# A change to a kernel

A Trainium2 kernel in raw Bass for eight cores. Each change is traced through the code before it is run; then its result is given, and at the end why.

## The inputs

From the reference program:

~~~python
kernel_name = 'mk_hybrid_d1_jaxref_1024_0c121e'
~~~

The reference program's inputs, by name, type and shape, before any split over the cores:

~~~text
L0_attn_a_x: float32 [8, 4096, 1024]
L0_attn_a_Wq: float32 [2048, 1024]
L0_attn_a_Wkv_down: float32 [64, 1024]
L0_attn_a_Wk_up: float32 [2048, 64]
L0_attn_a_Wv_up: float32 [2048, 64]
L0_attn_a_Wo: float32 [1024, 2048]
L0_attn_b_W_A: float32 [1024, 1024]
L0_attn_b_W_B: float32 [1024, 1024]
L0_attn_b_W_C: float32 [1024, 1024]
L0_ffn_signatures_raw: float32 [64, 1024]
L0_ffn_knot_values: float32 [8]
L0_ffn_temperature: float32 [1]
L0_ffn_compress_w1: float32 [1024, 256]
L0_ffn_compress_b1: float32 [256]
L0_ffn_compress_w2: float32 [256, 2]
L0_ffn_compress_b2: float32 [2]
L0_ffn_spline_w1: float32 [64, 2, 16]
L0_ffn_spline_b1: float32 [64, 16]
L0_ffn_spline_w2: float32 [64, 16, 1]
L0_ffn_spline_b2: float32 [64, 1]
L0_ffn_directions: float32 [64, 1024]
L0_ffn_norm_gamma: float32 [1024]
L0_ffn_norm_beta: float32 [1024]
L0_ffn_output_scale: float32 [1]
~~~

## The kernel

This version passes the check below. Parts that the changes do not touch are left out, as marked.

~~~python
import numpy as np
from contextlib import ExitStack
import concourse.bass as bass
import concourse.mybir as mybir
from concourse.bass_utils import run_bass_kernel_spmd
F32 = mybir.dt.float32
BF16 = mybir.dt.bfloat16
AF = mybir.ActivationFunctionType
ALU = mybir.AluOpType
AX = mybir.AxisListType
T = 4096
D = 1024
# ... lines 13 to 15 left out
SEMS = (
    "ar_ld at_e at_oc at_ov at_pv at_s bd_g bd_p bd_r bd_v cn_g cp_p cp_v cst_pool cst_sp ct_ld "
    "cw_ld cw_p di_ld di_p fb_p fb_v gb_ld ge_a h0_g isq_v ks_ld0 ks_ld1 ks_ld2 ks_ld3 ks_ld4 ks_p "
# ... lines 19 to 26 left out
def build_nc():
    nc = bass.Bass("TRN2", target_bir_lowering=False)
    I = {}
    def inp(name, shape, dt=F32):
        I[name] = nc.dram_tensor(name, shape, dt, kind="ExternalInput").ap()
# ... lines 32 to 44 left out
    xout = nc.dram_tensor("xout", [T, D], F32, kind="ExternalOutput").ap()
    xres = nc.dram_tensor("xres", [T, D], F32, kind="Internal").ap()
    def dscr(name, shape, dt):
        return nc.dram_tensor(name, shape, dt, kind="Internal").ap()
# ... lines 49 to 53 left out
    with ExitStack() as stack:
# ... lines 55 to 73 left out
        isg2 = isig[:, 6:7]
        isg4 = isig[:, 7:8]
        uf = [sbt(f"uf{w}", [128, 8]) for w in range(3)]
        spv = sbt("spv", [128, 16])
        negC = sbt("negC", [128, 32])
        lmx = sbt("lmx", [128, 16])
        epsv = sbt("epsv", [128, 1])
        halfv = sbt("halfv", [128, 32])
        mhalfv = sbt("mhalfv", [128, 2])
        onesq = sbt("onesq", [128, 128])
        indab = sbt("indab", [128, 256], BF16)
        bn6 = sbt("bn6", [128, 48])
        mvb = sbt("mvb", [128, 64])
        mvv = mvb.rearrange("p (i s) -> p i s", s=2)
        rsd = sbt("rsd", [128, 32])
        nbs = sbt("nbs", [128, 32])
        s1A, ssA, m2A, veA, rsA, nbA = [sbt(f"lnA{i}", [128, 2]) for i in range(6)]
        s1B, ssB, m2B, veB, rsB, muB = [sbt(f"lnB{i}", [128, 2]) for i in range(6)]
        s1C, ssC, m2C, veC, rsC, nbC = [sbt(f"lnC{i}", [128, 2]) for i in range(6)]
        cps = sbt("cps", [128, 4])
        cpt = sbt("cpt", [128, 4])
        tcl = sbt("tcl", [128, 16])
        tcc = sbt("tcc", [128, 16])
        sga = isig[:, 4:5]
        sba = isig[:, 5:6]
        gts = sbt("gts", [128, 16])
        eqs = sbt("eqs", [128, 16])
        ohc = sbt("ohc", [128, 16])
        ohl = sbt("ohl", [128, 16])
        mxs = sbt("mxs", [128, 4])
        pcs = sbt("pcs", [128, 128])
        prd = sbt("prd", [128, 128])
        oh_b = sbt("oh_b", [128, 128], BF16)
        ohT = sbt("ohT", [64, 256], BF16)
        hm1 = sbt("hm1", [128, 32])
        hm2 = sbt("hm2", [128, 32])
        mgs = sbt("mgs", [128, 4])
        mag = sbt("mag", [128, 2])
        BIG1 = sbt("BIG1", [128, 32768], BF16)
        BIG2 = sbt("BIG2", [128, 32768], BF16)
        WA = sbt("WA", [128, 16384], BF16)
        SCR = sbt("SCR", [128, 6144])
        SCB = sbt("SCB", [128, 8192], BF16)
        psA = pst("psA", [128, 2048])
        psB = pst("psB", [128, 2048])
        psA_b = psA.bitcast(BF16)
        psB_b = psB.bitcast(BF16)
        S = {n: stack.enter_context(nc.semaphore(n)) for n in SEMS}
        def f8(ap):
            return ap.rearrange("p (f n) -> p f n", f=8)
        def dram8(ap):
            return ap.rearrange("(c p) n -> p c n", p=128)
        xn = BIG1[:, 0:8 * T]
# ... lines 127 to 132 stand in the diff
            for dst, src in (
                (onesr_f[:], I["onesr"]), (w8_f[:], I["w8"]), (cj_t[:], I["cj"]),
                (cb1_c[:], I["cb1c"]), (cb2_t[:], I["cb2"]),
                (srow[0:1, 0:8], I["knots"]), (srow[0:1, 8:9], I["temp"]),
                (srow[0:1, 9:10], I["osc"]), (SUF[0:64, 3072:4096], I["sraw"]),
            ):
                y.dma_start(out=dst, in_=src).then_inc(S["cst_sp"], 16)
        def pool_setup_loads(g):
            g.dma_start(out=idn_b[:], in_=I["idn"]).then_inc(S["cst_pool"], 16)
            g.dma_start(out=spl_b[:], in_=I["spl"]).then_inc(S["cst_pool"], 16)
            g.dma_start(out=cw2_b[:].rearrange("p (c n) -> p c n", c=2),
                        in_=I["cw2"].rearrange("(c p) n -> p c n", p=128)).then_inc(S["cst_pool"], 16)
            g.dma_start(out=SUB[0:64, 2048:2056], in_=I["ind8"]).then_inc(S["cst_pool"], 16)
        def pool_setup(g):
            g.memset(epsv[:], 1e-5).then_inc(S["cn_g"], 1)
            g.memset(halfv[:], 0.5).then_inc(S["cn_g"], 1)
# ... lines 149 to 162 stand in the diff
            g.tensor_copy(SUB[64:72, 0:D], SUF[0:8, 2048:3072]).then_inc(S["set_g"], 1)
            g.wait_ge(S["set_g"], 2)
        def dve_setup(v):
            sv = S["set_v"]
            v.wait_ge(S["cst_sp"], 16 * N_CST_SP)
            v.tensor_tensor(srow[0:1, 16:23], srow[0:1, 1:8], srow[0:1, 0:7], ALU.subtract).then_inc(sv, 1)
            v.tensor_scalar_add(srow[0:1, 26:27], srow[0:1, 8:9], 1e-6).then_inc(sv, 1)
            v.wait_ge(sv, 2)
            v.reciprocal(srow[0:1, 24:25], srow[0:1, 26:27]).then_inc(sv, 1)
            v.tensor_copy(srow[0:1, 23:24], srow[0:1, 0:1]).then_inc(sv, 1)
            v.tensor_copy(srow[0:1, 25:26], srow[0:1, 9:10]).then_inc(sv, 1)
            v.wait_ge(S["set_p"], 1)
            v.tensor_copy(dkn[:, 0:8], psB[:, 1536:1544]).then_inc(sv, 1)
            v.tensor_copy(itemp[:], psB[:, 1544:1545]).then_inc(sv, 1)
            v.tensor_copy(oscb[:], psB[:, 1545:1546]).then_inc(sv, 1)
            v.wait_ge(sv, 7)
            v.tensor_scalar_mul(thsc[:], itemp[:], 0.5).then_inc(sv, 1)
            sraw = SUF[0:64, 3072:4096]
            v.tensor_single_scalar(SUF[0:64, 0:D], sraw, 0.3, ALU.is_gt).then_inc(sv, 1)
            v.tensor_single_scalar(SUF[0:64, 1024:2048], sraw, -0.3, ALU.is_lt).then_inc(sv, 1)
            v.wait_ge(sv, 11)
            v.tensor_tensor(SUF[0:64, 2048:3072], SUF[0:64, 0:D], SUF[0:64, 1024:2048],
                            ALU.subtract).then_inc(sv, 1)
            v.wait_ge(sv, 12)
            v.wait_ge(S["set_p"], 2)
            v.tensor_single_scalar(SUF[0:8, 0:D], psB[0:8, 0:1024], 0.0, ALU.is_gt).then_inc(sv, 1)
            v.tensor_single_scalar(SUF[0:8, 1024:2048], psB[0:8, 0:1024], 0.0, ALU.is_lt).then_inc(sv, 1)
            v.wait_ge(sv, 14)
            v.tensor_tensor(SUF[0:8, 2048:3072], SUF[0:8, 0:D], SUF[0:8, 1024:2048],
                            ALU.subtract).then_inc(sv, 1)
            for fc in range(8):
                v.wait_ge(S["set_p"], 3 + fc)
                v.tensor_copy(sigsT[:, fc * 72:(fc + 1) * 72], psB_b[:, 3072:3144]).then_inc(sv, 1)
        def pe_setup(t):
            t.wait_ge(S["set_v"], 5)
            t.matmul(psB[:, 1536:1546], onesr_f[:], srow[0:1, 16:26], start=True, stop=True).then_inc(S["set_p"], 1)
            t.wait_ge(S["set_g"], 1)
            t.wait_ge(S["cst_pool"], 16 * N_CST_POOL)
            for n in range(2):
                ins = t.matmul(psB[0:8, n * 512:(n + 1) * 512], SUB[0:64, 2048:2056],
                               SUB[0:64, n * 512:(n + 1) * 512], start=True, stop=True)
            ins.then_inc(S["set_p"], 1)
            t.wait_ge(S["set_g"], 2)
            t.wait_ge(S["set_v"], 15)
            for fc in range(8):
                if fc:
                    t.wait_ge(S["set_v"], 15 + fc)
                t.transpose(psB_b[:, 3072:3136], SUB[0:64, fc * 128:(fc + 1) * 128], idn_b[0:64, 0:64])
                t.transpose(psB_b[:, 3136:3144], SUB[64:72, fc * 128:(fc + 1) * 128],
                            idn_b[64:72, 64:72]).then_inc(S["set_p"], 1)
        NT = T // 128
        NXB = 5
        PROJ = {6: 0, 7: 1, 8: 2, 9: 3, 10: 4, 12: 5, 14: 6, 16: 7}
        WQ_STEP = {2: (0, 1), 3: (2, 3), 4: (4, 5), 5: (6, 7)}
        qTp = BIG2[:, 0:4 * T]
# ... lines 218 to 225 stand in the diff
        wvn = WA[:, 15360:16384]
        wkn = BIG2[:, 14336:15360]
        sqb = SCR.bitcast(BF16)[:, 10240:11264]
        def XT(i):
            return SCR[:, (i % NXB) * 1024:(i % NXB + 1) * 1024]
        def XNT(i):
            return SCB[:, (i % 4) * 1024:(i % 4 + 1) * 1024]
        def TP(i):
            return psA_b[:, (i % 2) * 1024:(i % 2 + 1) * 1024]
        def pr_bank(g):
            return psA[:, 1024 + (g % 2) * 512:1536 + (g % 2) * 512]
        def pr_dst(nb, c):
            if c == 0:
                return latT[:, nb * 512:(nb + 1) * 512]
            return qTp[:, (4 * nb + c - 1) * 512:(4 * nb + c) * 512]
        def sp_front(y):
            for i in range(NT):
                if i >= NXB:
                    y.wait_ge(S["l1_ap"], i - NXB + 1)
                y.dma_start(out=XT(i), in_=I["x"][i * 128:(i + 1) * 128, :]).then_inc(S[f"xn_ld{i % NXB}"], 16)
        def pool_front_loads(g):
            g.dma_start(out=wkn.rearrange("p (c n) -> p c n", c=16),
                        in_=I["wku"].rearrange("(c p) n -> p c n", p=128)).then_inc(S["wk_ld"], 16)
            for q in range(4):
                g.dma_start(out=WQN[:, q * 4096:(q + 1) * 4096].rearrange("p (c n) -> p c n", c=4),
                            in_=I["wq"].rearrange("(c p) n -> p c n", p=128)[:, q * 4:(q + 1) * 4, :]
                            ).then_inc(S[f"wq_ld{q}"], 16)
            for d in range(2):
                g.dma_start(out=WQPv[:, :, 512 + d * 64:576 + d * 64],
                            in_=dram8(I["wkvT"])).then_inc(S["kv_ld"], 16)
            g.dma_start(out=wvn.rearrange("p (c n) -> p c n", c=16),
                        in_=I["wvu"].rearrange("(c p) n -> p c n", p=128)).then_inc(S["wv_ld"], 16)
        def pool_front(g):
            g.wait_ge(S["wq_p"], 8)
            g.dma_start(out=WQN.rearrange("p (c n) -> p c n", c=16),
                        in_=I["woT"].rearrange("(c p) n -> p c n", p=128)).then_inc(S["wo_w"], 16)
            for nb in range(8):
                for c in range(5):
                    n = 5 * nb + c
                    if c in (0, 2, 4):
                        g.wait_ge(S["pr_v"], 3 * nb + c // 2 + 1)
                    else:
                        g.wait_ge(S["pr_a"], 2 * nb + (c + 1) // 2)
                    if n >= 2:
                        g.wait_ge(S["bd_p"], n - 1)
                    sl = pr_dst(nb, c)
                    g.tensor_tensor(sqb[:, (n % 2) * 512:(n % 2 + 1) * 512], sl, sl, ALU.mult).then_inc(S["bd_g"], 1)
            g.wait_ge(S["pr_p"], 40)
            g.memset(ub[0], 0.03125).then_inc(S["sp_i"], 1)
            g.memset(ub[1], 0.03125).then_inc(S["sp_i"], 1)
            g.dma_start(out=f8(WN[0]), in_=dram8(I["wa"])).then_inc(S["sn_ld0"], 16)
            g.dma_start(out=f8(WN[1]), in_=dram8(I["waT"])).then_inc(S["t1_ld"], 16)
            g.dma_start(out=f8(WN[2]), in_=dram8(I["wb"])).then_inc(S["sn_ld1"], 16)
            g.wait_ge(S["fb_p"], 8)
# ... lines 280 to 292 left out
        def dve_nbias(v, j):
            v.wait_ge(S["l1_r"], 2 * j + 2)
            v.scalar_tensor_tensor(nbs[:, 2 * j:2 * j + 2], mvv[:, 2 * j:2 * j + 2, 0], -1.0,
                                   rsd[:, 2 * j:2 * j + 2], ALU.mult, ALU.mult).then_inc(S["l1_nb"], 1)
# ... lines 297 to 320 left out
                    ins = t.transpose(TP(i)[:, fc * 128:(fc + 1) * 128], XNT(i)[:, fc * 128:(fc + 1) * 128], idn_b[:])
                ins.then_inc(S["l1_tp"], 1)
        def pe_wqp(t, h):
            if h == 0:
                t.wait_ge(S["wk_ld"], 16)
                t.wait_ge(S["set_v"], 23)
            if h % 2 == 0:
                t.wait_ge(S[f"wq_ld{h // 2}"], 16)
            if h:
                t.wait_ge(S["wq_a"], h)
            for mc in range(8):
                for dc in range(2):
                    c = 2 * h + dc
                    ins = t.matmul(psB[:, 1536 + mc * 64:1600 + mc * 64],
                                   WQN[:, c * 1024 + mc * 128:c * 1024 + (mc + 1) * 128],
                                   wkn[:, c * 64:(c + 1) * 64], start=(dc == 0), stop=(dc == 1))
            ins.then_inc(S["wq_p"], 1)
        def act_wqp(s, h):
            s.wait_ge(S["wq_p"], h + 1)
            s.copy(WQPv[:, :, h * 64:(h + 1) * 64],
                   psB[:, 1536:2048].rearrange("p (c m) -> p c m", c=8)).then_inc(S["wq_a"], 1)
        def wait_pr_free(e, g):
            nb, c = divmod(g, 5)
            if c in (0, 2, 4):
                e.wait_ge(S["pr_v"], 3 * nb + c // 2 + 1)
            else:
                e.wait_ge(S["pr_a"], 2 * nb + (c + 1) // 2)
        def pe_proj(t, nb):
            if nb == 0:
                t.wait_ge(S["wq_a"], 8)
                t.wait_ge(S["kv_ld"], 32)
                t.wait_ge(S["set_v"], 23)
            t.wait_ge(S["l1_te"], 4 * nb + 4)
            for c in range(5):
                g = 5 * nb + c
                m0 = 512 if c == 0 else (c - 1) * 128
                if g >= 2:
                    wait_pr_free(t, g - 2)
                for kc in range(8):
                    ins = t.matmul(pr_bank(g), WQP[:, kc * 640 + m0:kc * 640 + m0 + 128],
                                   xn[:, kc * T + nb * 512:kc * T + (nb + 1) * 512],
                                   start=(kc == 0), stop=(kc == 7))
                ins.then_inc(S["pr_p"], 1)
                if c == 1:
                    t.wait_ge(S["pr_v"], 3 * nb + 1)
                    if nb:
                        t.wait_ge(S["lt_v"], nb)
                    for k in range(4):
                        o = nb * 512 + k * 128
                        ins = t.transpose(psB_b[:, 2048 + k * 64:2112 + k * 64], latT[0:64, o:o + 128], idn_b[0:64, 0:64])
                    ins.then_inc(S["lt_p"], 1)
                if c >= 2:
                    pe_bound(t, 5 * nb + c - 2)
            pe_bound(t, 5 * nb + 3)
# ... lines 375 to 381 stand in the diff
            for a in range(1 if n % 5 == 0 else 2):
                ins = t.matmul(psB[:, a * 512:(a + 1) * 512], indab[:, a * 128:(a + 1) * 128],
                               sqb[:, (n % 2) * 512:(n % 2 + 1) * 512], start=True, stop=True)
            ins.then_inc(S["bd_p"], 1)
        def dve_bound(v, n):
            nb, c = divmod(n, 5)
            v.wait_ge(S["bd_p"], n + 1)
            if c == 0:
                v.reduce_max(lmx[:, nb:nb + 1], psB[:, 0:512], axis=AX.X).then_inc(S["bd_v"], 1)
            else:
                v.reduce_max(negC[:, nb * 4 + c - 1:nb * 4 + c], psB[:, 0:1024], axis=AX.X).then_inc(S["bd_v"], 1)
        def dve_pev(v, nb, c):
            g = 5 * nb + c
            v.wait_ge(S["pr_p"], g + 1)
            v.tensor_copy(pr_dst(nb, c), pr_bank(g)).then_inc(S["pr_v"], 1)
        def dve_proj(v, nb):
# ... lines 398 to 405 stand in the diff
            dve_bound(v, 5 * nb + 1)
            dve_pev(v, nb, 4)
            for c in range(2, 5):
                dve_bound(v, 5 * nb + c)
        def act_proj(s, nb):
            for c in (1, 3):
                g = 5 * nb + c
                s.wait_ge(S["pr_p"], g + 1)
                s.copy(pr_dst(nb, c), pr_bank(g)).then_inc(S["pr_a"], 1)
        def pe_front(t):
            for j in range(17):
                if j < 16:
                    pe_tr(t, j)
                for h in WQ_STEP.get(j, ()):
                    pe_wqp(t, h)
                if j in PROJ:
                    pe_proj(t, PROJ[j])
        def dve_front(v):
            for j in range(18):
                if j < 16:
                    dve_stats(v, j)
                if 1 <= j < 17:
                    dve_nbias(v, j - 1)
                if j - 1 in PROJ:
                    dve_proj(v, PROJ[j - 1])
            v.wait_ge(S["bd_v"], 40)
            v.reduce_max(lmx[:, 8:9], lmx[:, 0:8], axis=AX.X).then_inc(S["bd_v"], 1)
            v.wait_ge(S["bd_v"], 41)
            v.tensor_scalar(negC[:], negC[:], lmx[:, 8:9], None, ALU.mult).then_inc(S["bd_v"], 1)
# ... lines 435 to 441 stand in the diff
                if 1 <= j < 17:
                    act_apply(s, j - 1)
                if j >= 2:
                    act_tev(s, j - 2)
                for h in WQ_STEP.get(j - 2, ()):
                    act_wqp(s, h)
                if j - 1 in PROJ:
                    act_proj(s, PROJ[j - 1])
        NKT = T // 128
# ... lines 451 to 457 stand in the diff
        VB = BIG1[:, 28672:29696]
        JK = [BIG1[:, 29696:30720], WA[:, 10240:11264]]
        ub = [BIG1[:, 30720:31744], BIG1[:, 31744:32768], WA[:, 15360:16384]]
        OC = SCR[:, 4096:5120]
        ORC = SCR[:, 5120:6144]
        FB = psB[:, 1024:2048]
        FB_b = psB_b[:, 2048:4096]
        SLOTS_SP = [(k, w) for w in range(3) for k in range(NIT)]
        NSLOT = len(SLOTS_SP)
        A_AT, A_STEP = 20, 22
        SIG_AT = 254
        BC_AT = [264 + 31 * k for k in range(NIT)] + [626 + 30 * k for k in range(NIT)]
        XP = [WN[0], WN[1], SCR.bitcast(BF16)[:, 0:8192], SCB[:, 0:8192]]
        NLEV = 8
        NUNIT = 24 * NLEV - 8
        POW_ST = {3: m16_d, 4: m32_d, 5: m64_d, 6: m128_d, 7: m256_d}
        def item_tiles(kind, a):
            if kind in "gn":
                return 1
            return 2 if kind == "v" or (kind == "u" and a % 24 >= 16) else 4
        def items():
            out = [(1 + 2 * g, "v", g, 0) for g in range(8)]
            free, u, bc, g1 = 17, 0, 0, False
            def put(n, kind, a, h=0):
                out.append((n, kind, a, h))
                return n + item_tiles(kind, a)
            sums = 0
# ... lines 485 to 491 stand in the diff
                    free = put(put(n, "s", k, 0), "s", k, 1)
                elif n < SIG_AT:
                    if u < 24 and n >= A_AT + A_STEP and (n + 4 - A_AT) // A_STEP == k:
                        free = put(n, "u", u)
                        u += 1
                    else:
                        free = n + 1
                elif not g1:
                    free = put(n, "g", 0)
                    g1 = True
                    free += 6
                elif bc < 2 * NIT and n >= BC_AT[bc]:
                    free = put(put(n, "s", NIT + bc, 0), "s", NIT + bc, 1)
                    bc += 1
                elif bc == NIT and ("g", 1) not in [(i[1], i[2]) for i in out] and n >= BC_AT[NIT - 1] + 16:
                    free = put(n, "g", 1)
                elif u < NUNIT:
                    if u % 24 == 0 and free == out[-1][0] + item_tiles(*out[-1][1:3]) and out[-1][1] == "u":
                        n += 2
                    free = put(n, "u", u)
# ... lines 512 to 530 stand in the diff
        def lev_out(l):
            return (XP[2], XP[3]) if l % 2 == 0 else (XP[0], XP[1])
        def fb(x):
            return FB[:, (x % 2) * 512:(x % 2 + 1) * 512]
        def pe_item(t, x, q):
            kind, a, h = IT[x][1:]
            if q == 0 and x >= 2:
                t.wait_ge(S["fb_v"], x - 1)
            if kind == "v":
                hp, n = divmod(a, 2)
                hd, dc = divmod(q, 2)
                c = 2 * (2 * hp + hd) + dc
                if x == 0 and q == 0:
                    t.wait_ge(S["wo_w"], 16)
                    t.wait_ge(S["wv_ld"], 16)
                ins = t.matmul(fb(x)[hd * 64:(hd + 1) * 64, :], wvn[:, c * 64:(c + 1) * 64],
                               WQN[:, c * 1024 + n * 512:c * 1024 + (n + 1) * 512], start=(dc == 0), stop=(dc == 1))
                last = q == 3
            elif kind == "s":
                k, w = SLOTS_SP[a]
                if q == 0 and h == 0:
                    if k == 0:
                        t.wait_ge(S[f"sn_ld{w}"], 16)
                        t.wait_ge(S["sp_i"], w + 1)
                    else:
                        t.wait_ge(S[f"sp_u{w}"], k)
                ins = t.matmul(fb(x), ub[w][:, q * 128:(q + 1) * 128], WSP[w][:, q * 1024 + h * 512:q * 1024 + (h + 1) * 512],
                               start=(q == 0), stop=(q == 7))
                last = q == 7
# ... lines 560 to 565 stand in the diff
                if q == 0:
                    if a == 0:
                        t.wait_ge(S["t1_ld"], 16)
                    elif r == 0:
                        t.wait_ge(S["fb_v"], X_OF["u", a - 1, 0] + 1)
                if r < 16:
                    hh, mc = divmod(r, 8)
                    nat, tr = lev_in(l)
                    ins = t.matmul(fb(x), nat[:, q * 1024 + mc * 128:q * 1024 + (mc + 1) * 128],
                                   tr[:, q * 1024 + hh * 512:q * 1024 + (hh + 1) * 512], start=(q == 0), stop=(q == 7))
                else:
                    b = r - 16
                    ins = t.transpose(FB_b[:, (x % 2) * 1024 + q * 128:(x % 2) * 1024 + (q + 1) * 128],
                                      lev_out(l)[1][:, q * 1024 + b * 128:q * 1024 + (b + 1) * 128], idn_b[:])
                last = q == 7
            if last:
                ins.then_inc(S["fb_p"], 1)
            return last
        def pe_attn(t):
            t.wait_ge(S["pr_v"], 24)
            t.wait_ge(S["pr_a"], 16)
            t.wait_ge(S["lt_v"], 8)
            t.wait_ge(S["l1_te"], 32)
            def emit_QK(n):
                s, kt = divmod(n, NKT)
                if n >= 2:
                    t.wait_ge(S["at_e"], n - 1)
                for a in range(2):
                    ins = t.matmul(psA[:, (n % 2) * 1024 + a * 512:(n % 2) * 1024 + (a + 1) * 512],
                                   latT[a * 64:(a + 1) * 64, kt * 128:(kt + 1) * 128],
                                   qTp[a * 64:(a + 1) * 64, s * 512:(s + 1) * 512], start=True, stop=True)
                ins.then_inc(S["at_s"], 1)
            def emit_PV(n):
                s, kt = divmod(n, NKT)
                t.wait_ge(S["at_e"], n + 1)
# ... lines 601 to 609 stand in the diff
            for n in range(NTL + 12):
                if n + 2 < NTL:
                    emit_QK(n + 2)
                if n in IT_OF:
                    x, q = IT_OF[n], 0
                if x is not None:
                    for _ in range(4 if IT[x][1] == "u" and IT[x][2] % 24 >= 16 else 2):
                        if x is not None and pe_item(t, x, q):
                            x = None
                        q += 1
                if n < NTL:
                    emit_PV(n)
        def act_attn(s):
            s.wait_ge(S["bd_v"], 42)
            s.activation(negC[:], negC[:], AF.Ln, bias=epsv[:]).then_inc(S["bd_r"], 1)
            s.wait_ge(S["bd_r"], 1)
            s.activation(negC[:], negC[:], AF.Exp, scale=0.5).then_inc(S["bd_r"], 1)
            s.wait_ge(S["bd_v"], 43)
            s.wait_ge(S["pr_p"], 40)
# ... lines 629 to 635 stand in the diff
            for i in range(NSLOT):
                k, w = SLOTS_SP[i]
                if k < NIT - 1:
                    g.wait_ge(S["sp_j"], jn(i) + 1)
                    g.tensor_tensor(spv[:, 8 + w:9 + w], spv[:, w:w + 1], mhalfv[:, 0:1], ALU.pow).then_inc(S["sp_rn"], 1)
                else:
                    if w == 1:
                        g.wait_ge(S["fb_p"], X_OF["s", i, 1] + 1)
                        g.wait_ge(S["sp_j"], jn(i))
                        g.dma_start(out=f8(WN[2]), in_=dram8(I["wc"])).then_inc(S["sn_ld2"], 16)
                    if w < 2:
                        g.wait_ge(S["fb_v"], X_OF["g", w, 0] + 1)
                        g.tensor_tensor(isig[:, w:w + 1], isig[:, w:w + 1], halfv[:, 0:1], ALU.pow).then_inc(S["sg_g"], 1)
            g.wait_ge(S["at_pv"], 16 * NKT)
            g.dma_start(out=f8(WBT), in_=dram8(I["wbT"])).then_inc(S["wb_ld"], 16)
            g.wait_ge(S["sp_j"], jn(NSLOT))
            g.dma_start(out=dirs_b, in_=I["dirs"]).then_inc(S["di_ld"], 16)
        def jn(n):
            return sum(9 if k < NIT - 1 else 1 for k, w in SLOTS_SP[:n])
        def rn_count(n):
            return sum(1 for k, w in SLOTS_SP[:n + 1] if k < NIT - 1)
        def dve_out(v, s):
            v.wait_ge(S["at_pv"], NKT * (s + 1))
            if s:
# ... lines 660 to 676 stand in the diff
            if kind == "v":
                v.tensor_copy(WVO[:, a * 512:(a + 1) * 512], fb(x)).then_inc(S["fb_v"], 1)
            elif kind == "s":
                w = SLOTS_SP[a][1]
                if a:
                    v.wait_ge(S["sp_j"], jn(a))
                v.tensor_copy(VB[:, h * 512:(h + 1) * 512], fb(x)).then_inc(S["fb_v"], 1)
                if h:
# ... lines 685 to 690 stand in the diff
                v.wait_ge(S["sg_v"], a + 1)
                v.tensor_tensor(isig[:, a:a + 1], fb(x)[:, 0:1], spv[:, 12 + a:13 + a], ALU.mult).then_inc(S["fb_v"], 1)
            else:
                l, r = divmod(a, 24)
                if r == 0 and l >= 5:
                    v.wait_ge(S["pw_st"], 16 * (l - 4))
                if r < 16:
                    hh, mc = divmod(r, 8)
                    dst = lev_out(l)[1][:, mc * 1024 + hh * 512:mc * 1024 + (hh + 1) * 512]
                    if l == 1:
                        if r == 0:
                            v.wait_ge(S["isq_v"], 2)
                        v.tensor_scalar(dst, fb(x), isg4, None, ALU.mult).then_inc(S["fb_v"], 1)
                    else:
                        v.tensor_copy(dst, fb(x)).then_inc(S["fb_v"], 1)
                else:
                    b = r - 16
                    v.tensor_copy(lev_out(l)[0][:, b * 1024:(b + 1) * 1024],
                                  FB_b[:, (x % 2) * 1024:(x % 2 + 1) * 1024]).then_inc(S["fb_v"], 1)
        def dve_spec_dot(v, i, c):
            k, w = SLOTS_SP[i]
            q = jn(i) + 1 + c
            v.wait_ge(S["sp_j"], q - 1)
            v.scalar_tensor_tensor(JK[q % 2], WSP[w][:, c * 1024:(c + 1) * 1024], 1.0, VB, ALU.mult, ALU.mult,
                                   accum_out=uf[w][:, c:c + 1]).then_inc(S["sp_j"], 1)
        def dve_spec_u(v, i):
            k, w = SLOTS_SP[i]
            if k < NIT - 1:
                v.wait_ge(S["sp_j"], jn(i + 1))
                v.wait_ge(S["sp_rn"], rn_count(i))
                v.tensor_scalar(ub[w].rearrange("p (c m) -> p c m", c=8),
                                uf[w][:, 0:8].unsqueeze(2).to_broadcast([128, 8, 128]),
                                spv[:, 8 + w:9 + w], None, ALU.mult).then_inc(S[f"sp_u{w}"], 1)
            else:
                v.wait_ge(S[f"sp_u{w}"], NIT - 1)
                ubv = ub[w].rearrange("p (c m) -> p c m", c=8)[:, :, 0]
                v.scalar_tensor_tensor(uf[w][:, 0:8], ubv, 1.0, ubv, ALU.mult, ALU.mult,
                                       accum_out=spv[:, 4 + w:5 + w]).then_inc(S["sp_uu"], 1)
        def dve_scales(v, w):
            iv = S["isq_v"]
            v.wait_ge(S["sg_g"], w + 1)
            if w == 0:
                v.tensor_tensor(isg2, isig[:, 0:1], isig[:, 0:1], ALU.mult).then_inc(iv, 1)
                v.wait_ge(iv, 1)
                v.tensor_tensor(isg4, isg2, isg2, ALU.mult).then_inc(iv, 1)
                v.reciprocal(sga, isig[:, 0:1]).then_inc(iv, 1)
            else:
                v.wait_ge(iv, 3)
                v.tensor_tensor(sba, sga, isig[:, 1:2], ALU.mult).then_inc(iv, 1)
        def dve_attn(v):
            for n in range(NTL + 24):
                if n and n % NKT == 0 and n <= NTL:
                    dve_out(v, n // NKT - 1)
                if n in E_OF:
                    dve_item(v, E_OF[n])
                if n in N_OF:
                    dve_norm(v, *N_OF[n])
# ... lines 748 to 753 left out
        def sp_attn(y):
            for k, l in enumerate(sorted(POW_ST)):
                y.wait_ge(S["fb_v"], X_OF["u", 24 * l + 15, 0] + 1)
# ... lines 757 to 759 left out
        def pe_sigma_c(t):
            t.wait_ge(S["sp_uu"], 3)
            t.wait_ge(S["fb_v"], NX)
            t.matmul(FB[:, 0:1], onesq[:], spv[:, 6:7], start=True, stop=True).then_inc(S["sp_us"], 1)
        def dve_sigma_c(v):
            v.wait_ge(S["sp_us"], 1)
            v.wait_ge(S["sp_j"], jn(NSLOT))
            v.reciprocal(spv[:, 14:15], spv[:, 2:3]).then_inc(S["sg_v"], 1)
            v.wait_ge(S["sg_v"], 3)
            v.tensor_tensor(isig[:, 2:3], FB[:, 0:1], spv[:, 14:15], ALU.mult).then_inc(S["sg_v"], 1)
# ... lines 770 to 785 left out
        XNB = WA[:, 0:4096]
        xnT = WA[:, 4096:6144]
        X3N = WA[:, 6144:8192]
        cw1_b = WA[:, 8192:10240]
        dirs_b = WA[0:64, 10240:11264]
        hsb = [WA[:, 11264:13312], WA[:, 13312:15360]]
        hge = WA[:, 15360:15872]
# ... lines 793 to 797 left out
        R_d = WA[:, 0:8192]
        CT = R_b
        Y = psA[:, 0:1024]
        TB = [psA_b[:, 2048:3072], psB_b[:, 1024:2048]]
        CWB = psA[:, 1536:2048]
        MI = psB[:, 0:512]
        MI_b = psB_b[:, 0:1024]
        SB = [psB[:, 1024:1536], psB[:, 1536:2048]]
# ... lines 806 to 810 left out
        def rs_sem(q, t, kind):
            return S[f"rs_{kind}{(2 * q + t) % SLOTS}"]
# ... lines 813 to 822 left out
        def sp_tail(y, app):
# ... lines 824 to 838 left out
            if app == 0:
                y.wait_ge(S["pw_st"], 80)
                y.wait_ge(S["fb_p"], XU_LAST + 1)
                y.dma_start(out=gam_t, in_=I["gam"]).then_inc(S["gb_ld"], 16)
                y.wait_ge(S["at_ov"], NOV * NST)
# ... lines 844 to 900 left out
        def pe_dirs(t, app, g, a):
# ... lines 902 to 904 left out
            elif g + 1 < NG:
# ... lines 906 to 912 left out
        def pe_tr2(t, app, g):
            q = app * NG + g
            for a in range(2):
# ... lines 916 to 918 left out
                elif app == 1 and g == 0:
# ... lines 920 to 925 left out
        def square_places():
            out = {}
            for app in range(2):
                for k in range(-2, NG + 2):
                    for kind, g, a in (("c", k - 1, 0), ("c", k - 1, 1), ("a", k + 1, 0), ("a", k + 1, 1),
                                       ("b", k, 0), ("b", k, 1)):
                        if 0 <= g < NG and not (kind == "c" and app == 1):
                            out[kind, app * NG + g, a] = len(out)
            return out
        SQ_AT = square_places()
        def act_sq(s, kind, q, a, src, acc):
            n = SQ_AT[kind, q, a]
# ... lines 938 to 1000 left out
        def dve_ln(v, sem, n, s1, ss, m2, ve):
            v.tensor_tensor(m2[:], s1[:], s1[:], ALU.mult).then_inc(S[sem], 1)
            v.wait_ge(S[sem], n + 1)
            v.scalar_tensor_tensor(ve[:], ss[:], float(D), m2[:], ALU.mult, ALU.subtract).then_inc(S[sem], 1)
            v.wait_ge(S[sem], n + 2)
            v.tensor_scalar(ve[:], ve[:], 1.0 / (D * D), 1e-5, ALU.mult, ALU.add).then_inc(S[sem], 1)
        def dve_x2(v, app, g, a):
# ... lines 1008 to 1013 left out
            v.scalar_tensor_tensor(rs_tile(q, a), Y, scale, rs_tile(q, a), ALU.mult, ALU.add,
# ... lines 1015 to 1022 left out
        def dve_nba(v, app, g):
            q = app * NG + g
            v.wait_ge(S["la_g"], q + 1)
            v.scalar_tensor_tensor(nbA[:], s1A[:], -1.0 / D, rsA[:], ALU.mult, ALU.mult).then_inc(S["la_v"], 1)
# ... lines 1027 to 1039 left out
        def dve_calib(v, n, src, dst):
            rv = S["rt_v"]
            u = pcs.rearrange("p (s j) -> p s j", j=8)
            v.scalar_tensor_tensor(u, src.unsqueeze(2).to_broadcast([128, 16, 8]), 3.5,
                                   cj_t[:].unsqueeze(1).to_broadcast([128, 16, 8]), ALU.mult, ALU.add).then_inc(rv, 1)
# ... lines 1045 to 1047 left out
            v.tensor_tensor(u, u, dkn[:].unsqueeze(1).to_broadcast([128, 16, 8]), ALU.mult).then_inc(rv, 1)
            v.wait_ge(rv, n + 3)
            v.reduce_sum(dst, u, axis=AX.X).then_inc(rv, 1)
        def dve_first(v, n, src, dst):
# ... lines 1052 to 1060 left out
            v.tensor_tensor(e3, e3, w8_f[:].unsqueeze(1).to_broadcast([128, 2, 8]), ALU.mult).then_inc(rv, 1)
# ... lines 1062 to 1074 left out
        def dve_route2(v, app, g):
# ... lines 1076 to 1080 left out
            for a in range(2):
                o4 = ohc[:, a * 8:(a + 1) * 8].unsqueeze(2).to_broadcast([128, 8, 8])
                ins = v.tensor_tensor(prd[:, a * 64:(a + 1) * 64].rearrange("p (c l) -> p c l", c=8),
                                      th3[:, a, :].rearrange("p (c l) -> p c l", c=8), o4, ALU.mult)
# ... lines 1085 to 1092 left out
        def dve_onehot(v, app, g):
# ... lines 1094 to 1096 left out
            for a in range(2):
                ins = v.tensor_tensor(oh_b[:, a * 64:(a + 1) * 64].rearrange("p (c l) -> p c l", c=8),
                                      ohc[:, a * 8:(a + 1) * 8].unsqueeze(2).to_broadcast([128, 8, 8]),
                                      ohl[:, a * 8:(a + 1) * 8].unsqueeze(1).to_broadcast([128, 8, 8]), ALU.mult)
# ... lines 1101 to 1107 left out
        def dve_mag(v, app, g):
# ... lines 1109 to 1119 left out
            v.tensor_tensor(h1, pr[:, :, 0:16], c3[:, :, 0:1].to_broadcast([128, 2, 16]), ALU.mult).then_inc(mv, 1)
            v.tensor_tensor(h2, pr[:, :, 16:32], c3[:, :, 1:2].to_broadcast([128, 2, 16]), ALU.mult).then_inc(mv, 1)
# ... lines 1122 to 1126 left out
            v.scalar_tensor_tensor(h2, h1, 0.0, pr[:, :, 48:64], ALU.max, ALU.mult).then_inc(mv, 1)
# ... lines 1128 to 1132 left out
            v.tensor_scalar(mag[:], mgs[:, 2:4], oscb[:], None, ALU.mult).then_inc(mv, 1)
        def dve_y(v, app, g, a):
# ... lines 1135 to 1141 left out
            v.scalar_tensor_tensor(xnt(q, a), Y, mag[:, a:a + 1], xnt(q, a), ALU.mult, ALU.add,
                                   accum_out=s1B[:, a:a + 1]).then_inc(S["y_v"], 1)
        def dve_lnb(v, app, g):
# ... lines 1145 to 1150 left out
            v.tensor_scalar(muB[:], s1B[:], 1.0 / D, None, ALU.mult).then_inc(S["lb_v"], 1)
        def dve_z(v, app, g, a):
# ... lines 1153 to 1159 left out
            v.scalar_tensor_tensor(tz, xnt(q, a), muB[:, a:a + 1], gam_t, ALU.subtract, ALU.mult).then_inc(S["z_v"], 1)
# ... lines 1161 to 1163 left out
            v.scalar_tensor_tensor(rs_tile(q, a), tz, rsB[:, a:a + 1], rs_tile(q, a), ALU.mult, ALU.add,
                                   accum_out=s1C[:, a:a + 1]).then_inc(S["z_v"], 1)
        def pe_wo(t, g, a):
            if g == 0 and a == 0:
                t.wait_ge(S["at_ov"], NOV * NST)
            if a:
                t.wait_ge(S["x2_v"], 2 * g + 1)
            elif g >= 2:
                t.wait_ge(S["y_v"], 2 * (g - 2) + 2)
            elif g == 1:
                t.wait_ge(S["x2_v"], 2)
            for hp in range(4):
                o = (g // 2 * 4 + hp) * 512 + (g % 2) * 256 + a * 128
                for n in range(2):
                    ins = t.matmul(Y[:, n * 512:(n + 1) * 512], OTp[:, o:o + 128],
                                   WVO[:, hp * 1024 + n * 512:hp * 1024 + (n + 1) * 512], start=(hp == 0), stop=(hp == 3))
            ins.then_inc(S["wo_p"], 1)
        def pe_add_b(t, i, mc, last):
            o = (mc % 2) * 256
            return t.matmul(SB[mc // 2 % 2][:, o:o + 256], idn_b[:], bblk(i)[:, mc * 256:(mc + 1) * 256],
                            start=True, stop=last)
# ... lines 1185 to 1291 left out
        def act_tail0(s):
            s.wait_ge(S["fb_p"], XU_LAST + 1)
# ... lines 1294 to 1341 left out
        def dve_nbc(v, g):
            v.wait_ge(S["lc_g"], g + 1)
            v.scalar_tensor_tensor(nbC[:], s1C[:], -1.0 / D, rsC[:], ALU.mult, ALU.mult).then_inc(S["lc_v"], 1)
# ... lines 1345 to 1380 left out
        def pool_tail0(g):
            g.wait_ge(S["at_pv"], NST * NKT)
# ... lines 1383 to 1413 left out
        def pe_chunk(t):
            for s in range(KSP):
                d = 1 << s
                ps = psA if s % 2 == 0 else psB
# ... lines 1418 to 1446 left out
        def dve_chunk(v):
            for s in range(KSP):
                d = 1 << s
                ps = psA if s % 2 == 0 else psB
# ... lines 1451 to 1492 left out
        def pe_ys(t, g, a):
# ... lines 1494 to 1500 left out
            elif g >= 2:
                t.wait_ge(S["y_v"], 2 * (q - 2) + 2)
            elif g == 1:
# ... lines 1504 to 1679 left out
def kernel(**inputs):
# ... lines 1681 to 1684 left out
    for c, r in enumerate(res.results):
        out[c, token_order()] = np.asarray(r["xout"], np.float32)
    return out
~~~

## The check

Each version is built for the chip and then run in the instruction-level simulator with its race detector on. The run must end, and the outputs must be finite and agree with the reference within bounds. A version can fail by a data race, a semaphore race, a deadlock, NaN or inf, wrong values, a read of memory that it has not written, or a refusal by the build. The simulator fills memory that was never written with NaN and refuses most reads of bytes that still belong to an earlier tile.

## Change 1, to the kernel above

~~~diff
--- before.py
+++ after.py
@@ -127,6 +127,7 @@
         xnv = f8(xn)
         N_CST_SP = 9
         N_CST_POOL = 4
+        NCN = 13
         SUF = BIG2.bitcast(F32)
         SUB = BIG2[:, 10240:14336]
         def sp_setup(y):
@@ -149,14 +150,17 @@
             g.memset(mhalfv[:], -0.5).then_inc(S["cn_g"], 1)
             g.memset(onesq[:], 1.0).then_inc(S["cn_g"], 1)
             g.memset(indab[:], 0.0).then_inc(S["cn_g"], 1)
-            g.memset(LAv[:, :, 0:64], 1.0).then_inc(S["cn_g"], 1)
-            g.memset(LAv[:, :, 128:192], 1.0).then_inc(S["cn_g"], 1)
+            g.memset(ONC[:], 1.0).then_inc(S["cn_g"], 1)
+            g.memset(SEL[:], 0.0).then_inc(S["cn_g"], 1)
             g.wait_ge(S["cn_g"], 7)
             g.memset(indab[0:64, 0:128], 1.0).then_inc(S["cn_g"], 1)
             g.wait_ge(S["cn_g"], 8)
             g.memset(indab[64:128, 128:256], 1.0).then_inc(S["cn_g"], 1)
+            for j in range(4):
+                g.wait_ge(S["cn_g"], 9 + j)
+                g.memset(SEL[j * 32:(j + 1) * 32, (j % 2) * 64:(j % 2 + 1) * 64], 0.03125).then_inc(S["cn_g"], 1)
             g.wait_ge(S["set_v"], 12)
-            g.wait_ge(S["cn_g"], 9)
+            g.wait_ge(S["cn_g"], NCN)
             g.tensor_copy(SUB[0:64, 0:D], SUF[0:64, 2048:3072]).then_inc(S["set_g"], 1)
             g.wait_ge(S["set_v"], 15)
             g.wait_ge(S["set_g"], 1)
@@ -218,8 +222,9 @@
         OTp = BIG2[:, 4 * T:8 * T]
         WQN = BIG2[:, 16384:32768]
         latT = WA[:, 0:4096]
-        LA = WA[:, 4096:10240]
-        LAv = LA.rearrange("p (k c) -> p k c", c=192)
+        LAv = WA[:, 4096:6144].rearrange("p (k c) -> p k c", c=64)
+        ONC = WA[:, 6144:6176]
+        SEL = WA.bitcast(F32)[:, 3200:3328]
         WQP = WA[:, 10240:15360]
         WQPv = WQP.rearrange("p (c m) -> p c m", m=640)
         WVO = WA[:, 11264:15360]
@@ -375,7 +380,7 @@
             pe_bound(t, 5 * nb + 4)
         def pe_bound(t, n):
             if n == 0:
-                t.wait_ge(S["cn_g"], 9)
+                t.wait_ge(S["cn_g"], NCN)
             t.wait_ge(S["bd_g"], n + 1)
             if n:
                 t.wait_ge(S["bd_v"], n)
@@ -398,8 +403,8 @@
             dve_pev(v, nb, 0)
             v.wait_ge(S["lt_p"], nb + 1)
             if nb == 0:
-                v.wait_ge(S["cn_g"], 9)
-            v.tensor_copy(LAv[:, 4 * nb:4 * nb + 4, 64:128],
+                v.wait_ge(S["cn_g"], NCN)
+            v.tensor_copy(LAv[:, 4 * nb:4 * nb + 4, :],
                           psB_b[:, 2048:2304].rearrange("p (k c) -> p k c", k=4)).then_inc(S["lt_v"], 1)
             dve_pev(v, nb, 2)
             dve_bound(v, 5 * nb)
@@ -435,7 +440,7 @@
             v.wait_ge(S["bd_r"], 2)
             v.tensor_scalar(negC[:], negC[:], -0.0625 * 1.01, -1.0, ALU.mult, ALU.add).then_inc(S["bd_v"], 1)
         def act_front(s):
-            s.wait_ge(S["cn_g"], 9)
+            s.wait_ge(S["cn_g"], NCN)
             for j in range(18):
                 if j < 16:
                     act_rstd(s, j)
@@ -451,7 +456,7 @@
         NST = 32
         NTL = NST * NKT
         NIT = 11
-        NOV = 10
+        NOV = 5
         WN = [BIG1[:, w * 8192:(w + 1) * 8192] for w in range(3)]
         WSP = [WN[0], WN[2], WN[2]]
         PT = BIG1[:, 24576:28672]
@@ -485,7 +490,7 @@
             while u < NUNIT or bc < 2 * NIT or sums < NST:
                 n = free
                 k = (n - A_AT) // A_STEP
-                if False:
+                if sums < NST and n >= 32 * (sums + 1) + 2:
                     free = put(n, "n", sums)
                     sums += 1
                 elif n >= A_AT and k < NIT and ("s", k) not in [(i[1], i[2]) for i in out]:
@@ -512,19 +517,18 @@
                     u += 1
                 else:
                     free = n + 1
-                    sums = NST
             return out
         IT = items()
         NX = len(IT)
         X_OF = {i[1:]: x for x, i in enumerate(IT)}
         XU_LAST = X_OF["u", NUNIT - 1, 0]
         IT_OF = {i[0]: x for x, i in enumerate(IT)}
-        E_OF = {i[0] + item_tiles(i[1], i[2]) + 1: x for x, i in enumerate(IT) if i[1] != "n"}
+        E_OF = {i[0] + item_tiles(i[1], i[2]) + 1: x for x, i in enumerate(IT)}
         V_AT = [IT[X_OF["s", i, 1]][0] + 5 for i in range(NSLOT)]
         D_OF = {V_AT[i] + 1 + c: (i, c) for i in range(NSLOT) if SLOTS_SP[i][0] < NIT - 1 for c in range(8)}
         U_OF = {V_AT[i] + (10 if SLOTS_SP[i][0] < NIT - 1 else 1): i for i in range(NSLOT)}
         G_OF = {IT[X_OF["g", w, 0]][0] + 5: w for w in range(2)}
-        N_OF = {NKT * (s + 1) + 2 + 2 * j: (s, j) for s in range(NST) for j in range(10)}
+        N_OF = {IT[X_OF["n", s, 0]][0] + 4 + 2 * j: (s, j) for s in range(NST) for j in range(5)}
         assert IT[-1][0] <= NTL + 8 and XU_LAST < NX
         def lev_in(l):
             return (XP[0], XP[1]) if l % 2 == 0 else (XP[2], XP[3])
@@ -560,6 +564,10 @@
             elif kind == "g":
                 t.wait_ge(S["sp_uu"], a + 1)
                 ins = t.matmul(fb(x)[:, 0:1], onesq[:], spv[:, 4 + a:5 + a], start=True, stop=True)
+                last = True
+            elif kind == "n":
+                t.wait_ge(S["at_oc"], a + 1)
+                ins = t.matmul(fb(x), SEL[:], OC[:, 512:1024], start=True, stop=True)
                 last = True
             else:
                 l, r = divmod(a, 24)
@@ -601,9 +609,15 @@
                 if kt == 0 and s:
                     t.wait_ge(S["at_oc"], s)
                 p = PT[:, (n % 4) * 1024:(n % 4 + 1) * 1024]
-                t.matmul(psB[:, 0:512], LAv[:, kt, 64:192], p[:, 0:512], start=(kt == 0), stop=(kt == NKT - 1))
-                t.matmul(psB[:, 512:1024], LAv[:, kt, 0:128], p[:, 512:1024], start=(kt == 0),
-                         stop=(kt == NKT - 1)).then_inc(S["at_pv"], 1)
+                for a in range(2):
+                    ins = t.matmul(psB[a * 64:(a + 1) * 64, 0:512], LAv[:, kt, :], p[:, a * 512:(a + 1) * 512],
+                                   start=(kt == 0), stop=(kt == NKT - 1))
+                if kt % 2:
+                    for j in range(4):
+                        o = ((n - 1) % 4 + j // 2) * 1024 + (j % 2) * 512
+                        ins = t.matmul(psB[j * 32:(j + 1) * 32, 512:1024], ONC[:], PT[:, o:o + 512],
+                                       start=(kt == 1), stop=(kt == NKT - 1))
+                ins.then_inc(S["at_pv"], 1)
             emit_QK(0)
             emit_QK(1)
             x, q = None, 0
@@ -629,7 +643,7 @@
             for n in range(NTL):
                 s.wait_ge(S["at_s"], n + 1)
                 if n >= 4:
-                    s.wait_ge(S["at_pv"], n - 3)
+                    s.wait_ge(S["at_pv"], n - 3 + (n + 1) % 2)
                 s.activation(PT[:, (n % 4) * 1024:(n % 4 + 1) * 1024], psA[:, (n % 2) * 1024:(n % 2 + 1) * 1024], AF.Exp,
                              bias=negC[:, n // NKT:n // NKT + 1], scale=0.0625).then_inc(S["at_e"], 1)
         def pool_attn(g):
@@ -660,17 +674,14 @@
                 v.wait_ge(S["at_ov"], NOV * s)
             v.tensor_copy(OC, psB[:, 0:1024]).then_inc(S["at_oc"], 1)
         def dve_norm(v, s, j):
+            x = X_OF["n", s, 0]
             if j == 0:
-                v.wait_ge(S["at_oc"], s + 1)
-            if j < 8:
-                a, c = j // 4, (j % 4) * 128
-                v.reciprocal(ORC[a * 64:(a + 1) * 64, c:c + 128],
-                             OC[64 - a * 64:128 - a * 64, a * 512 + c:a * 512 + c + 128]).then_inc(S["at_ov"], 1)
+                v.wait_ge(S["fb_v"], x + 1)
+            if j < 4:
+                v.reciprocal(ORC[:, j * 128:(j + 1) * 128], OC[:, 512 + j * 128:640 + j * 128]).then_inc(S["at_ov"], 1)
             else:
-                a = j - 8
-                v.wait_ge(S["at_ov"], NOV * s + 4 * a + 4)
-                v.tensor_tensor(OTp[a * 64:(a + 1) * 64, s * 512:(s + 1) * 512], OC[a * 64:(a + 1) * 64, a * 512:(a + 1) * 512],
-                                ORC[a * 64:(a + 1) * 64, 0:512], ALU.mult).then_inc(S["at_ov"], 1)
+                v.wait_ge(S["at_ov"], NOV * s + 4)
+                v.tensor_tensor(OTp[:, s * 512:(s + 1) * 512], OC[:, 0:512], ORC[:, 0:512], ALU.mult).then_inc(S["at_ov"], 1)
         def dve_item(v, x):
             kind, a, h = IT[x][1:]
             v.wait_ge(S["fb_p"], x + 1)
@@ -685,6 +696,8 @@
                     v.wait_ge(S["fb_v"], x + 1)
                     v.scalar_tensor_tensor(JK[jn(a) % 2], VB, 1.0, VB, ALU.mult, ALU.mult,
                                            accum_out=spv[:, w:w + 1]).then_inc(S["sp_j"], 1)
+            elif kind == "n":
+                v.tensor_copy(OC[:, 512:1024], fb(x)).then_inc(S["fb_v"], 1)
             elif kind == "g":
                 v.wait_ge(S["sp_j"], jn(NIT * (a + 1)))
                 v.reciprocal(spv[:, 12 + a:13 + a], spv[:, a:a + 1]).then_inc(S["sg_v"], 1)
~~~

### Trace

1. Hunks in order.
 - `NCN = 13` is new.
 - `pool_setup`: the two `LAv` ones-memsets become `ONC` and `SEL` memsets. Four 32-row `SEL` memsets follow, and the waits go to `NCN`.
 - WA map: `LAv` is 4096:6144 [128,32,64], `ONC` is 6144:6176, and `SEL` is fp32 3200:3328, which is bf16 6400:6656.
 - `pe_bound`, `dve_proj` and `act_front` wait for `NCN`; the `LAv` copy fills 64 columns.
 - `NOV` goes from 10 to 5.
 - `items`: kind "n" becomes live. `E_OF` includes "n" and `N_OF` has 5 steps per s.
 - `pe_item` gets an "n" matmul into `fb(x)`.
 - `emit_PV`: two 64-column matmuls into psB bank 0, and on odd kt four 32-column matmuls into bank 1.
 - `act_attn`: the at_pv wait gains `(n + 1) % 2`.
 - `dve_norm` is rewritten and `dve_item` gets an "n" copy into OC.

2. cn_g count. epsv, halfv, mhalfv, onesq, indab, ONC and SEL make 7, matching `wait_ge(S["cn_g"], 7)`. The two indab halves give 8 and 9. For j=0..3 the waits are 9, 10, 11, 12, and the last increment gives 13 = NCN. The zero memset of SEL is complete by the wait for 7, so the partial writes are ordered after it. Only Pool increments here.

3. WA overlap. latT ends at 4096, LAv at 6144, ONC at 6176; SEL occupies 6400:6656 and WQP starts at 10240. JK[1], WVO, wvn and ub[2] all sit at 10240 or above. SEL starts at byte 12800, a multiple of 4. In the tail, xnT is 4096:6144 and X3N is 6144:8192, which covers SEL. The last SEL read comes after the final at_pv, while `pool_tail0` first waits for `at_pv`. Does it write 6400:6656? Its body is left out. cw1_b at 8192:10240 misses SEL, and X3N by its name is a computed tile of the tail. `pe_wo` waits for `at_ov, NOV * NST`, which follows the last SEL matmul. No printed line races.

4. LAv contents. `dve_proj` copies psB_b 2048:2304 as (4,64) into `LAv[:, 4*nb:4*nb+4, :]`, equal shapes. Over nb=0..7 that fills 32 slots. `pe_attn` waits lt_v 8 before reading. ONC and SEL are covered on PE by the `pe_bound` wait for NCN, earlier on the same queue.

5. PV values. Bank 0: a=0 writes partitions 0:64 and a=1 writes 64:128, from p's halves. The old layout put the latent product at the same partitions, in separate banks. Does the second `start` destroy the first group? The Trainium skill's PSUM page gives the zero region as bank × written quadrants; quadrants 0-1 and 2-3 are separate, so no.
 Bank 1: at kt=1, j=0..3 each starts its own quadrant. Odd kt through 31 accumulate, and `stop` at kt=31 is odd. With n=1, o is 0, 512, 1024, 1536; with n=3, (n-1)%4=2 gives 2048 to 3584. So j=0 and j=2 carry a=0 of tiles n-1 and n, and j=1 and j=3 carry a=1.

6. SEL. Row blocks 0 and 2 have 1/32 in columns 0:64; blocks 1 and 3 have it in columns 64:128. Each block holds 32 equal sums, so the product is exactly (even sum + odd sum) at 0:64 for a=0 and at 64:128 for a=1. Both operands are fp32, the moving size is 512, and the output is one bank. The values agree with the old denominator.

7. Is an output at partition 96 with 32 columns legal? The Trainium skill's TensorE page lists tile positions 0/32/64/96 and requires the column position to match the output's start. K is 128 for all, so there is one row tile; different column tiles may share a bank. That supports the operand. The builder's own inference for 96 has no printed precedent, so some risk stays.

8. PT reuse. Exp n overwrites the slot of n-4. For n=4, tile 0 is also read by PV(1), and the wait is 4-3+1=2, so PV(0) and PV(1) are done. For n=5 the wait is 2, so PV(1) is done. For n=1022 it is 1020, so PV(1019) is done, which reads 1018. Deadlock? Exp n needs PV(n-3), which PE issues before QK(n), and that PV needs only exp n-3. Closed by program order.

9. Schedule. "n" for s becomes eligible at 32(s+1)+2: 34, 66, … 1026. The longest atomic blocker is an "s" pair of 8 tiles, or the 7 tiles of "g", so the lag is about 7. With E at +2 and norm at +4..+12, the norm ends near 32(s+1)+21. That precedes `dve_out` of s+1 at 32(s+2) in DVE order, so its wait `NOV * s` is met by earlier instructions.
 Before 254, about three u's fit per 22-tile step, so all 24 fit. "g" at 254 sets free to 261 and n(7) goes there. The remaining work is 544 tiles of u, 176 of "s", 1 of "g", 23 of "n" and up to 14 of gaps: 262+758=1020. Then idle to 1026 for n(31). The assert limit is 1032, the PE loop ends at 1036, and the last norm is at 1038 < 1048.

10. Key collisions. Items do not overlap and E keys are end+1, hence distinct. N keys are 32±7 apart over a span of 8, so also distinct. The one-tile "n" returns `last = True` at q=0, so x is freed at once.

11. Could the shifts starve a power-iteration step? In phase A a u starts no later than 5 tiles before the next "s", so "n" delays "s" by at most about 1. U comes 19 tiles after the slot start, so 20 < 22. In phase B the delay is about 7, so 26 < 30. For level 1 and isq_v, scales come at 254+5=259, and the first level-1 u starts at 262, with E at 267. DVE order is kept.

12. Deadlock at "n". PE at iteration 34 waits at_oc 1. DVE makes it at its iteration 32, needing at_pv 32, from PE iteration 31. For s=31, PE at 1026 waits at_oc 32, produced at DVE iteration 1024, which `n <= NTL` allows. Every wait looks backwards.

13. OC hazards. The SEL matmul reads OC[:,512:1024] after at_oc; the DVE copy back waits fb_p x+1, which follows that read. `dve_norm` waits fb_v x+1 before the reciprocals. The removed at_oc wait: is OC[:,0:512] still ordered for the final multiply? at_oc s+1 → PE → fb_p → DVE orders it. ORC is covered by `NOV * s + 4`, four reciprocals then one multiply, 5 per s. The next reciprocals follow `dve_out`, which waits for all 5.

14. FB slots. The "n" matmul passes `fb_v, x - 1` at q==0, and every item increments fb_p and fb_v once, so indices derived from X_OF, XU_LAST and NX follow. `XU_LAST + 1` now precedes the last "n"; OC, ORC and SEL are still protected by at_ov 160.

15. Weighing. Arithmetic, counts and orders close. The riskiest new access is the four-quadrant sum reading PT from the previous tile; `n - 3 + (n + 1) % 2` closes it. What remains is the builder's view of partition 96 and hidden tail writes over SEL. The forecast is a pass.

Verdict before the run: it passes the check (chance of passing: 80 in 100).

### Result

The version passed the check. It also gave the right result on a Trainium2 chip.

## Why change 1 passed

A near version failed with a data race:

~~~text
RaceCondition: Serialization hazard (Pool instruction with Q7 core 0 writing SBUF partitions 64-79 then Pool instruction with Q7 core 4 writing SBUF partitions 64-79): the earlier instruction is Pool instruction #26 and engine Pool is only synchronized with Pool instructions through #24 when the current instruction issues; two Q7 cores both reading, or both writing, the same 16 SBUF partitions at the same time can corrupt data and hang the Pool engine (seen on trn2 hardware). Make the Pool engine wait for the earlier instruction's completion before it issues the current one.
Earlier instruction:
[cut]
~~~

From that version to this one (the hunks that bear on the fault; 7 others are left out):

~~~diff
--- before.py
+++ after.py
@@ -128,5 +128,5 @@
         N_CST_SP = 9
         N_CST_POOL = 4
-        NCN = 15
+        NCN = 13
         SUF = BIG2.bitcast(F32)
         SUB = BIG2[:, 10240:14336]
@@ -151,12 +151,12 @@
             g.memset(onesq[:], 1.0).then_inc(S["cn_g"], 1)
             g.memset(indab[:], 0.0).then_inc(S["cn_g"], 1)
-            g.memset(LAZ[:, 64:128], 0.0).then_inc(S["cn_g"], 1)
-            g.memset(ONZ[:], 0.0).then_inc(S["cn_g"], 1)
+            g.memset(ONC[:], 1.0).then_inc(S["cn_g"], 1)
             g.memset(SEL[:], 0.0).then_inc(S["cn_g"], 1)
+            g.wait_ge(S["cn_g"], 7)
+            g.memset(indab[0:64, 0:128], 1.0).then_inc(S["cn_g"], 1)
             g.wait_ge(S["cn_g"], 8)
-            g.memset(indab[0:64, 0:128], 1.0).then_inc(S["cn_g"], 1)
             g.memset(indab[64:128, 128:256], 1.0).then_inc(S["cn_g"], 1)
-            g.memset(ONZ[:, 0:32], 1.0).then_inc(S["cn_g"], 1)
             for j in range(4):
+                g.wait_ge(S["cn_g"], 9 + j)
                 g.memset(SEL[j * 32:(j + 1) * 32, (j % 2) * 64:(j % 2 + 1) * 64], 0.03125).then_inc(S["cn_g"], 1)
             g.wait_ge(S["set_v"], 12)
~~~

The easiest place to break was the chain of partial memsets on Pool. `SEL` is zeroed over all partitions, then four 32-row blocks are set to 0.03125, each starting at a different partition. The settled rule counts Q7 cores from the operand's start partition, so partitions 64-79 belong to core 4 in an instruction starting at 0 and to core 0 in one starting at 64. Two such writes need a Pool wait between them.

This version has one before each write: `g.wait_ge(S["cn_g"], 7)` completes both zero memsets before `indab[0:64, 0:128]`, `g.wait_ge(S["cn_g"], 8)` precedes `indab[64:128, 128:256]`, and `g.wait_ge(S["cn_g"], 9 + j)` precedes each `SEL` block.

The near version waited once, for 8, then issued both half `indab` memsets, `ONZ[:, 0:32]` and the four `SEL` memsets with no wait between them. Its message says core 0 wrote 64-79, then core 4 wrote 64-79, with Pool synchronized through #24 and the earlier instruction #26. Among the printed Pool memsets only `indab[64:128, 128:256]` followed by `ONZ[:, 0:32]` fits: the first starts at 64, the second at 0, and `indab[0:64, 0:128]` stands between the wait and #26. The bytes differ; the rule goes by partitions.

The trace in hindsight. The forecast was right. Step 2 decided it: its waits 7, 8, 9 to 12 and NCN recount correctly, but it closed byte order and the count without stating the Q7-core rule.

Step 9: "PE loop ends at 1036" gives the exclusive bound of `range(NTL + 12)` with NTL = 1024; the last index is 1035. The item at 1026 fits.

Step 11 recounts correctly: n(7) takes 261, the u branch adds 2 when `u % 24 == 0` only after a "u", and `BC_AT[0]` is 264, so the first level-1 u starts at 262 and its E is 262+4+1 = 267.

The pass settles the doubts on partition 96 and the tail writes, both resting on left-out or builder facts.

To carry over. When Pool memsets with different start partitions write the same partitions, even in different buffers, check for a wait on the earlier one's completion before the next issues, because the Q7 cores are counted from each operand's start.
